# A change to a kernel

A Trainium2 kernel in raw Bass. Each change is traced through the code before it is run; then its result is given, and at the end why.

## The inputs

From the reference program:

~~~python
kernel_name = 'mk_audio_tower_d2_tok_audfeat1024_r4_9b015f'
~~~

The reference program's inputs, by name, type and shape:

~~~text
x: float32 [64, 125, 128]
L0_tok_w1: float32 [512, 1024]
L0_tok_b1: float32 [512]
L0_tok_w2: float32 [256, 512]
L0_tok_b2: float32 [256]
L0_tok_ln1_s: float32 [2, 256]
L0_tok_ln1_b: float32 [2, 256]
L0_tok_wq: float32 [2, 256, 256]
L0_tok_bq: float32 [2, 256]
L0_tok_wk: float32 [2, 256, 256]
L0_tok_bk: float32 [2, 256]
L0_tok_wv: float32 [2, 256, 256]
L0_tok_bv: float32 [2, 256]
L0_tok_wo: float32 [2, 256, 256]
L0_tok_bo: float32 [2, 256]
L0_tok_ln2_s: float32 [2, 256]
L0_tok_ln2_b: float32 [2, 256]
L0_tok_ffw1: float32 [2, 64, 256]
L0_tok_ffb1: float32 [2, 64]
L0_tok_ffw2: float32 [2, 256, 64]
L0_tok_ffb2: float32 [2, 256]
L0_attn_W_dq: float32 [128, 256]
L0_attn_W_uq: float32 [256, 128]
L0_attn_W_dkv: float32 [128, 256]
L0_attn_W_uk: float32 [256, 128]
L0_attn_W_uv: float32 [256, 128]
L0_attn_W_o: float32 [256, 256]
L0_ffn_w1: float32 [1024, 256]
L0_ffn_b1: float32 [1024]
L0_ffn_w2: float32 [256, 1024]
L0_ffn_b2: float32 [256]
L1_attn_in_proj_w: float32 [2, 1024, 256]
L1_attn_in_proj_b: float32 [2, 1024]
L1_attn_conv_w: float32 [2, 512, 1, 5]
L1_attn_conv_b: float32 [2, 512]
L1_attn_x_proj_w: float32 [2, 96, 512]
L1_attn_dt_proj_w: float32 [2, 512, 64]
L1_attn_dt_proj_b: float32 [2, 512]
L1_attn_A_log: float32 [2, 512, 16]
L1_attn_D: float32 [2, 512]
L1_attn_out_proj_w: float32 [2, 256, 512]
L1_attn_out_proj_b: float32 [2, 256]
L1_attn_norm_w: float32 [2, 256]
L1_attn_norm_f_w: float32 [256]
L1_ffn_w_router: float32 [256]
L1_ffn_W1: float32 [256, 1024]
L1_ffn_b1: float32 [1024]
L1_ffn_W2: float32 [1024, 256]
L1_ffn_b2: float32 [256]
~~~

## The kernel

This version passes the check below. Parts that the changes do not touch are left out, as marked.

~~~python
from contextlib import ExitStack
import concourse.bass as bass
from concourse import mybir
F32 = mybir.dt.float32
BF16 = mybir.dt.bfloat16
ALU = mybir.AluOpType
ACT = mybir.ActivationFunctionType
AX = mybir.AxisListType.X
RMAX = bass.bass_isa.ReduceOp.max
P = 128
SEQS, T, D = 64, 16, 256
TOKENS = SEQS * T
GROUP = 512
GROUPS = TOKENS // GROUP
TILES = GROUP // P
DT = D // P
EPS = 1e-5
TOK_EPS = 1e-12
LAYERS = 2
MLP_IN, MLP_HID = 1024, 512
TOK_HEADS, TOK_DK = 8, 32
TOK_FF = D // 4
MLA_HEADS, MLA_HS, LATENT = 16, 16, 128
FFN = 1024
# ... lines 25 to 30 stand in the diff
class Steps:
    def __init__(self, eng, sem):
        self.eng, self.sem, self.n = eng, sem, 0
    def step(self, ins):
        ins.then_inc(self.sem, 1)
        self.n += 1
        return self.n
    def settle(self):
        if self.n:
            self.eng.wait_ge(self.sem, self.n)
def named(mem, names):
    names = names.split()
    return dict(zip(names, mem.pool[:len(names)], strict=True))
def end_block(nc, mem):
    nc.gpsimd.sem_clear(mem.numbers)
    nc.all_engine_barrier()
class Arena:
    def __init__(self, tensor, size):
        self.tensor, self.size, self.at = tensor, size, 0
    def take(self, *shape, dtype=F32, rows=P):
# ... lines 51 to 53 left out
        words = n if dtype == F32 else (n + 1) // 2
        view = self.tensor[0:rows, self.at:self.at + words]
        self.at += words
        assert self.at <= self.size, (self.at, self.size)
        if dtype != F32:
# ... lines 59 to 64 left out
def spread(ap, axis, n):
    shape = list(ap.shape)
    shape.insert(axis, n)
    return ap.unsqueeze(axis).broadcast_to(shape)
# ... lines 69 to 73 left out
        ins = v.bn_aggr(mv[:, t, :], stats[:, t, :])
# ... lines 75 to 78 left out
def norm_rstd(pool, own, var, rstd, minus_half, eps, rstd_ready, n):
# ... lines 80 to 82 left out
    pool.tensor_tensor(rstd, rstd, minus_half, ALU.pow).then_inc(rstd_ready, 1)
    pool.wait_ge(rstd_ready, n)
def norm_apply(v, src, mv, rstd, z, z_ready):
    for t in range(TILES):
        v.tensor_scalar(z[:, t, :], src[:, t, :], mv[:, t, 0:1], rstd[:, t:t + 1],
                        ALU.subtract, ALU.mult).then_inc(z_ready, 1)
def turn_tiles(pe, z, ident, banks, turned):
    for f in range(DT):
        for t in range(TILES):
            ins = pe.transpose(banks[:, f, t * P:(t + 1) * P], z[:, t, f * P:(f + 1) * P], ident)
        ins.then_inc(turned, 1)
def token_mlp(nc, ctx, mem, dram):
# ... lines 95 to 97 left out
    KT, HT = MLP_IN // P, MLP_HID // P
# ... lines 99 to 105 left out
    ps, res = mem.ps, mem.res
    with nc.Block() as block:
        @block.sync
        def _(sp):
            for k in range(KT):
                sp.dma_start(w1[:, k, :], dram["tok_w1"][:, k, :]).then_inc(slices[k], 16)
                sp.dma_start(x[:, k, :], dram["tok_x"][:, k, :]).then_inc(slices[k], 16)
        @block.scalar
        def _(act):
            act.dma_start(mem.consts, dram["consts"]).then_inc(s["small"], 16)
            act.dma_start(b1, dram["tok_b1"]).then_inc(s["small"], 16)
            act.dma_start(b2, dram["tok_b2"]).then_inc(s["small"], 16)
            act.dma_start(w2, dram["tok_w2"]).then_inc(s["small"], 16)
            act.wait_ge(s["small"], 64)
            for g in range(GROUPS):
                for m in range(HT):
                    act.wait_ge(s["hid_sum"], g * HT + m + 1)
                    act.activation(hid[:, g, m, :], ps[:, 4 * g + m, :], ACT.Relu,
                                   bias=b1[:, m:m + 1]).then_inc(s["hid_ready"], 1)
        @block.tensor
        def _(pe):
# ... lines 127 to 146 left out
        def _(v):
            v.wait_ge(s["small"], 64)
            for g in range(GROUPS):
                for h in range(2):
                    v.wait_ge(s["out_sum"], 2 * g + h + 1)
                    t = TILES * g + 2 * h
                    v.tensor_tensor(res[:, t:t + 2, :],
                                    ps[:, 4 * g + h, :].rearrange("p (t d) -> p t d", t=2),
                                    spread(b2, 1, 2), ALU.add).then_inc(s["out_ready"], 1)
# ... lines 156 to 165 left out
    cols = a.take(16)
    rows = a.take(2, D)
    stats, mv, rstd = a.take(GROUPS, TILES, 6), a.take(GROUPS, TILES, 2), a.take(GROUPS, TILES)
    z, hT = a.take(GROUPS, TILES, D), a.take(GROUPS, DT, GROUP)
# ... lines 170 to 175 left out
    ps, res = mem.ps, mem.res
    SCALE = TOK_DK ** -0.5
    def tiles_of(g):
        return res[:, TILES * g:TILES * (g + 1), :]
# ... lines 180 to 184 left out
            def _(sp):
                sp.dma_start(cols, dram["enc_cols"][layer, :, :]).then_inc(s["cols_in"], 16)
                sp.dma_start(wqkv, dram["enc_wqkv"][layer, :, :, :]).then_inc(s["qkv_in"], 16)
                sp.dma_start(rows, dram["enc_rows"][layer, :, :, :]).then_inc(s["rows_in"], 16)
                sp.dma_start(wo, dram["enc_wo"][layer, :, :, :]).then_inc(s["wo_in"], 16)
                sp.dma_start(ff1, dram["enc_ff1"][layer, :, :, :]).then_inc(s["ff_in"], 16)
                sp.dma_start(ff2, dram["enc_ff2"][layer, :, :]).then_inc(s["ff_in"], 16)
            @block.gpsimd
            def _(pool):
                own = Steps(pool, s["p_own"])
# ... lines 195 to 209 left out
                own = Steps(v, s["v_own"])
# ... lines 211 to 304 left out
                        turn_tiles(pe, z[:, g], mem.ident, ps[:, 4 * g + 2 * j:4 * g + 2 * j + 2, :], s["turned"])
# ... lines 306 to 372 left out
    own.step(v.tensor_reduce(out, src, AX, ALU.max, apply_absolute_value=True))
# ... lines 374 to 382 left out
def latent_attention_and_ffn(nc, ctx, mem, dram):
# ... lines 384 to 397 left out
    stats, mv, rstd = a.take(GROUPS, TILES, 6), a.take(GROUPS, TILES, 2), a.take(GROUPS, TILES)
    z, hT = a.take(GROUPS, TILES, D), a.take(GROUPS, DT, GROUP)
# ... lines 400 to 408 left out
    most, alls, scale, inverse = a.take(4), a.take(4), a.take(4), a.take(4)
# ... lines 410 to 415 left out
    ps, res, h = mem.ps, mem.res, mem.h
    SCALE = MLA_HS ** -0.5
    M = FFN // P
    def flat(ap):
        return ap.rearrange("p a b -> p (a b)")
    def tiles_of(g):
        return res[:, TILES * g:TILES * (g + 1), :]
    def two_tiles(g, b):
        return ps[:, 4 * g + b, :].rearrange("p (t d) -> p t d", t=2)
    with nc.Block() as block:
        @block.sync
        def _(sp):
            sp.dma_start(w, dram["mla"]).then_inc(s["mla_in"], 16)
            sp.dma_start(w1, dram["ffn_w1"]).then_inc(s["ffn_in"], 16)
            sp.dma_start(w2, dram["ffn_w2"]).then_inc(s["ffn_in"], 16)
            sp.dma_start(b1, dram["ffn_b1"]).then_inc(s["ffn_in"], 16)
            sp.dma_start(b2, dram["ffn_b2"]).then_inc(s["ffn_in"], 16)
        @block.gpsimd
        def _(pool):
            own = Steps(pool, s["p_own"])
# ... lines 436 to 466 left out
            own = Steps(v, s["v_own"])
# ... lines 468 to 569 left out
        def _(act):
# ... lines 571 to 599 left out
            for g in range(GROUPS):
                for m in range(M):
                    act.wait_ge(s["a_sum"], M * g + m + 1)
                    act.activation(hidden[:, g, m, :], ps[:, 4 * g + m % 4, :], ACT.Gelu,
                                   bias=b1s[:, m:m + 1], scale=prod[:, 0:1]).then_inc(s["a"], 1)
        @block.tensor
        def _(pe):
# ... lines 607 to 621 left out
                    turn_tiles(pe, z[:, g], mem.ident, ps[:, 4 * g:4 * g + 2, :], s["turned"])
# ... lines 623 to 649 left out
            for g in range(GROUPS):
                pe.wait_ge(s["v"], 2 * (g + 1))
                for t in range(TILES):
                    for f in range(DT):
                        for e in range(2):
                            col = t * P + (2 * f + e) * 32
                            for i in range(4):
                                for r in range(4):
                                    at = slice(t * P + 32 * i, t * P + 32 * i + 32)
# ... lines 659 to 663 left out
            for pair in range(2):
                for g in range(GROUPS):
# ... lines 666 to 668 left out
                    for t in (2 * pair, 2 * pair + 1):
                        for f in range(DT):
                            for e in range(2):
                                col = t * P + (2 * f + e) * 32
                                for r in range(4):
                                    head = 8 * f + 2 * r + e
                                    for i in range(4):
                                        rows_i = slice(32 * i, 32 * i + 32)
# ... lines 677 to 681 left out
                    ins.then_inc(s["o_sum"], 1)
# ... lines 683 to 694 left out
            for g in range(GROUPS):
                pe.wait_ge(s["a_q"], g + 1)
                for t in range(TILES):
                    for k in range(M):
                        ins = pe.matmul(ps[:, 4 * g + t // 2, (t % 2) * D:(t % 2 + 1) * D],
                                        hq[:, g, k, t * P:(t + 1) * P], w2q[:, k, :],
                                        start=(k == 0), stop=(k == M - 1))
# ... lines 702 to 1001 stand in the diff
    M = FFN // P
    a = mem.fresh()
    w1, w2 = a.take(DT, FFN), a.take(M, D)
    b1 = a.take(M)
    rows = a.take(3, D)
    squares, rstd = a.take(GROUPS, TILES), a.take(GROUPS, TILES)
    stats, mv = a.take(GROUPS, TILES, 6), a.take(GROUPS, TILES, 2)
    first, z, hT = a.take(GROUPS, TILES, D), a.take(GROUPS, TILES, D), a.take(GROUPS, DT, GROUP)
    score = a.take(GROUPS, TILES)
    each, seen, tmp, tied = (a.take(GROUPS, TILES, T) for _ in range(4))
    mine, rank, expo, weight = (a.take(GROUPS, TILES) for _ in range(4))
    hidden = a.take(GROUPS, M, GROUP)
    biased = a.take(GROUPS, TILES, D)
    ps, res, h = mem.ps, mem.res, mem.h
    def tiles_of(x, g):
        return x[:, TILES * g:TILES * (g + 1), :]
    with nc.Block() as block:
        @block.sync
        def _(sp):
            sp.dma_start(rows, dram["mod_rows"]).then_inc(s["small_in"], 16)
            sp.dma_start(b1, dram["mod_b1"]).then_inc(s["small_in"], 16)
            sp.dma_start(w1, dram["mod_w1"]).then_inc(s["w1_in"], 16)
            sp.dma_start(w2, dram["mod_w2"]).then_inc(s["w2_in"], 16)
            for g in range(GROUPS):
                sp.wait_ge(s["done"], TILES * (g + 1))
                out = dram["out"][g * GROUP:(g + 1) * GROUP, :].rearrange("(t p) d -> p t d", p=P)
                sp.dma_start(out, tiles_of(res, g)).then_inc(s["stored"], 16)
            sp.wait_ge(s["stored"], 16 * GROUPS)
        @block.gpsimd
        def _(pool):
            own = Steps(pool, s["p_own"])
            for g in range(GROUPS):
                pool.wait_ge(s["squares"], TILES * (g + 1))
# ... lines 1035 to 1037 left out
                pool.tensor_tensor(rstd[:, g], rstd[:, g], mem.minus_half, ALU.pow).then_inc(s["rstd"], 1)
                pool.wait_ge(s["rstd"], g + 1)
# ... lines 1040 to 1042 left out
            for g in range(GROUPS):
                pool.wait_ge(s["z"], TILES * (g + 1))
                pool.tensor_tensor(tiles_of(res, g), tiles_of(res, g), z[:, g], ALU.add).then_inc(s["x_added"], 1)
                pool.wait_ge(s["x_added"], g + 1)
        @block.scalar
        def _(act):
            for g in range(GROUPS):
                for t in range(TILES):
                    act.activation(z[:, g, t, :], h[:, TILES * g + t, :], ACT.Square,
                                   accum_out=squares[:, g, t:t + 1]).then_inc(s["squares"], 1)
            for g in range(GROUPS):
                for f in range(DT):
                    act.wait_ge(s["turned"], DT * g + f + 1)
                    act.activation(hT[:, g, f, :], ps[:, 4 * g + f, :], ACT.Copy).then_inc(s["hT"], 1)
            for g in range(GROUPS):
                act.wait_ge(s["minus"], g + 1)
                act.activation(expo[:, g], mine[:, g], ACT.Exp, scale=-1.0).then_inc(s["expo"], 1)
            act.wait_ge(s["small_in"], 32)
            for g in range(GROUPS):
                for m in range(M):
                    act.wait_ge(s["a_sum"], M * g + m + 1)
                    act.activation(hidden[:, g, m, :], ps[:, 4 * g + m % 4, :], ACT.Gelu_apprx_tanh,
                                   bias=b1[:, m:m + 1]).then_inc(s["a"], 1)
        @block.vector
        def _(v):
            own = Steps(v, s["v_own"])
            v.wait_ge(s["small_in"], 32)
            for g in range(GROUPS):
                v.wait_ge(s["rstd"], g + 1)
# ... lines 1072 to 1129 left out
                turn_tiles(pe, z[:, g], mem.ident, ps[:, 4 * g:4 * g + 2, :], s["turned"])
# ... lines 1131 to 1156 left out
def audio_tower(nc, dram):
    with ExitStack() as ctx:
        size = 53200
        tensor = ctx.enter_context(nc.sbuf_tensor("arena", [P, size], F32))
        ps = ctx.enter_context(nc.psum_tensor("banks", [P, 8, 512], F32))
        a = Arena(tensor, size)
        consts = a.take(CONSTS)
        mem = Memory()
        mem.ps, mem.consts = ps, consts
        mem.res = a.take(GROUPS * TILES, D)
        mem.h = a.take(GROUPS * TILES, D)
        at = 0
# ... lines 1169 to 1172 left out
        mem.ident, mem.same_seq, mem.causal, mem.parity, mem.minus_half, mem.seq_block, mem.slot, mem.before = parts
# ... lines 1174 to 1178 left out
        mem.fresh = fresh
        mem.pool = [ctx.enter_context(nc.semaphore(f"count{n}")) for n in range(SEMAPHORES)]
        mem.numbers = range(mem.pool[0].num, mem.pool[-1].num + 1)
        assert len(mem.numbers) == SEMAPHORES
        for block in BLOCKS:
# ... lines 1184 to 1192 left out
    step = np.arange(T)[None, :]
# ... lines 1194 to 1270 left out
~~~

## The check

Each version is built for the chip and then run in the instruction-level simulator with its race detector on. The run must end, and the outputs must be finite and agree with the reference within bounds. A version can fail by a data race, a semaphore race, a deadlock, NaN or inf, wrong values, a read of memory that it has not written, or a refusal by the build. The simulator fills memory that was never written with NaN and refuses most reads of bytes that still belong to an earlier tile. The race detector takes semaphore waits and drains, with what follows from them, as order. Queue order serves between TensorE's matmuls and transposes, except in the row-tile case below; on another engine it does not order a compute instruction's write after an earlier compute instruction's read, whatever the distance. It also counts as data races, when nothing orders them, two engines on one PSUM bank and 32-partition quadrant, reads included; two matmuls from different row tiles of one tiling mode into one bank and quadrant; and two Pool instructions in which different Q7 cores both read or both write the same 16 partitions, the cores being counted from each operand's start partition. A wait on an engine's compute instruction covers its earlier compute instructions. Most reads of SBUF or PSUM bytes last written under another tensor's name are refused, padding included.

## Change 1, to the kernel above

~~~diff
--- before.py
+++ after.py
@@ -25,6 +25,9 @@
 SEMAPHORES = 64
 ROUND = 12582912.0
 INNER, STATE, RANK, CONV = 512, 16, 64, 5
+KT = INNER // P
+CH, NC = 4, STATE // 4
+CHUNKS = NC * KT
 TOP = 8
 class Memory:
     pass
@@ -702,300 +705,368 @@
                     if t % 2:
                         ins.then_inc(s["f_sum"], 1)
     end_block(nc, mem)
+def mamba_plan():
+    SCANS, C = LAYERS * GROUPS, CHUNKS
+    jobs = []
+    for n in range(SCANS):
+        base = C * (n - 1)
+        at = {"norm": 5, "xs0": 6, "xs1": 6, "conv0": 7, "gate0": 8, "conv1": 9, "xproj": 10, "dt0": 11,
+              "dt1": 11, "gate1": 12}
+        first = {"norm": 0, "xs0": 1, "xs1": 2, "conv0": 3, "conv1": 4, "gate0": 5, "gate1": 6, "xproj": 7,
+                 "dt0": 8, "dt1": 9}
+        for what, p in at.items():
+            where = base + p if n else first[what] - 100
+            jobs.append((where, 0, (what.rstrip("01"), n, int(what[-1]) if what[-1] in "01" else 0)))
+        jobs.append((C * (n + 1) + 1, 0, ("out", n, 0)))
+        for part in range(NC):
+            q = NC * n + part
+            start = KT * q
+            for r, lead in enumerate((5, 4, 4, 3) if part else (4, 3, 3, 2)):
+                jobs.append((start - lead if q else -50, 1 + r, ("rows", q, r)))
+    jobs.sort()
+    slot = {job: k % 2 for k, (_, _, job) in enumerate(jobs)}
+    order = [job for _, _, job in jobs]
+    place = {job: p for p, _, job in jobs}
+    def with_chunks(items):
+        items = items + [(c, 10 ** 9, ("chunk", c, 0)) for c in range(C * SCANS)]
+        return [job for _, _, job in sorted(items)]
+    def later(p, by):
+        return p if p < 0 else p + by
+    tensor = with_chunks([(p, k, job) for k, (p, _, job) in enumerate(jobs)])
+    scalar, vector = [], []
+    for k, job in enumerate(order):
+        p, (what, n, _) = place[job], job
+        if what == "norm":
+            scalar.append((later(p, 1), k, ("square", n, 0)))
+            vector.append((p, k, ("z", n, 0)))
+        if what == "dt" and job[2] == 1:
+            vector.append((later(p, 2), k, ("delta", n, 0)))
+        if what in ("xproj", "out"):
+            vector.append((later(p, 1 if what == "xproj" else 2), k, job))
+        else:
+            scalar.append((later(p, 3), k, job))
+    for n in range(SCANS):
+        vector.append((C * (n + 1) + (1 if n < SCANS - 1 else 0), -1, ("y", n, 0)))
+    return tensor, with_chunks(scalar), with_chunks(vector), slot, order
 def mamba_layers(nc, ctx, mem, dram):
-    s = named(mem, """cols_in in_in x_in dt_in out_in rows_in sel_in zeroed diag
-        a_exp a_neg squares rstd z turned hT xs_sum xs gate_sum gate conv_sum u x_sum x bc3
-        dt_sum dt_free soft delta du bc_sum bc decay scanned weighted reduced y_free y
-        o_sum bo_added h_out v_own p_own""")
-    KT = INNER // P
-    CH, NC = 4, STATE // 4
+    s = named(mem, """cols_in in_in x_in dt_in out_in sel_in zeroed diag a_exp a_neg squares rstd z
+        turned hT xs_sum xs gate_sum gate conv_sum u x_sum x bc3 dt_sum dt_free soft delta du bc_sum bc
+        decay scanned weighted reduced y_free y o_sum bo_added h_out v_own p_own""")
     PAD = (CONV - 1) // 2
     SEQ = GROUP // T
+    SCANS = LAYERS * GROUPS
     a = mem.fresh()
     w_in = a.take(DT, 2 * INNER)
     w_conv = a.take(KT * CONV, P)
     w_x = a.take(KT, RANK + 2 * STATE)
     w_dt = a.take(INNER, rows=RANK)
     w_out = a.take(KT, D)
-    cols = a.take(48)
-    b_in, b_conv, b_dt, skip, w_norm, taps = (cols[:, 0:8], cols[:, 8:12], cols[:, 12:16], cols[:, 16:20],
-                                              cols[:, 20:22], cols[:, 24:44])
-    decay_log, decay_exp, decay_rate = a.take(KT, STATE), a.take(KT, STATE), a.take(KT, STATE)
-    b_out = a.take(D)
-    squares, rstd = a.take(GROUPS, TILES), a.take(GROUPS, TILES)
+    cols = a.take(LAYERS, 48)
+    decay_rate = a.take(LAYERS, KT, STATE)
+    b_out = a.take(LAYERS, D)
+    squares, rstd = a.take(SCANS, TILES), a.take(SCANS, TILES)
     select = a.take(2 * STATE, P, dtype=BF16, rows=96)
     zh = a.take(4, GROUP)
     z = zh[:, 0:2, :].rearrange("p a (t d) -> p (a t) d", d=D)
     hT = zh[:, 2:4, :]
     soft = zh
     padded = a.take(KT, SEQ, T + 2 * PAD)
-    u, gate = a.take(GROUPS, KT, GROUP), a.take(GROUPS, KT, GROUP)
-    delta, du = a.take(GROUPS, KT, GROUP), a.take(GROUPS, KT, GROUP)
+    u, gate = a.take(2, KT, GROUP), a.take(2, KT, GROUP)
+    delta, du = a.take(2, KT, GROUP), a.take(2, KT, GROUP)
     xd = a.take(GROUP, rows=96)
-    bc3 = a.take(GROUPS, GROUP, dtype=BF16, rows=96)
+    bc3 = a.take(2, GROUP, dtype=BF16, rows=96)
     rest = a.take(GROUP, rows=96)
     middle = a.take(GROUP, dtype=BF16, rows=96)
     bc = a.take(2, 2 * CH, GROUP)
     decay, work = a.take(2, CH, GROUP), a.take(2, CH, GROUP)
     ps, h = mem.ps, mem.h
-    CHUNKS = NC * KT
+    for_tensor, for_scalar, for_vector, slot, jobs = mamba_plan()
     def flat(ap):
         return ap.rearrange("p a b -> p (a b)")
     def steps_of(ap):
         return ap.rearrange("p (b t) -> p b t", t=T)
-    def tiles_of(g):
+    def tiles_of(n):
+        g = n % GROUPS
         return h[:, TILES * g:TILES * (g + 1), :]
-    PREPARE = ["norm", "xs", "gate", "conv", "xproj", "dt"]
-    BEFORE = {1: [("norm", 1)], 2: [("rows", 1), ("xs", 1)], 3: [("gate", 1)], 5: [("conv", 1)], 6: [("rows", 2)],
-              7: [("xproj", 1)], 8: [("dt", 1)], 10: [("rows", 3)], 14: [("rows", 4)], 17: [("y", 0)],
-              18: [("rows", 5)], 19: [("out", 0)], 22: [("rows", 6)], 26: [("rows", 7)]}
-    ORDER = [(p, 0) for p in PREPARE] + [("rows", 0)]
-    for c in range(GROUPS * CHUNKS):
-        ORDER += BEFORE.get(c, []) + [("chunk", c)]
-    ORDER += [("y", 1), ("out", 1)]
-    with nc.Fori(0, LAYERS) as layer:
-        with nc.Block() as block:
-            @block.sync
-            def _(sp):
-                sp.dma_start(cols, dram["mam_cols"][layer, :, :]).then_inc(s["cols_in"], 16)
-                sp.dma_start(decay_log, dram["mam_alog"][layer, :, :, :]).then_inc(s["cols_in"], 16)
-                sp.dma_start(w_in, dram["mam_in"][layer, :, :, :]).then_inc(s["in_in"], 16)
-                sp.dma_start(w_x, dram["mam_x"][layer, :, :, :]).then_inc(s["x_in"], 16)
-                sp.dma_start(w_dt, dram["mam_dt"][layer, :, :]).then_inc(s["dt_in"], 16)
-                sp.dma_start(select, dram["select"]).then_inc(s["sel_in"], 16)
-                sp.dma_start(b_out, dram["mam_bo"][layer, :, :]).then_inc(s["rows_in"], 16)
-                sp.dma_start(w_out, dram["mam_out"][layer, :, :, :]).then_inc(s["out_in"], 16)
-            @block.gpsimd
-            def _(pool):
-                own = Steps(pool, s["p_own"])
-                def scale_rows(g):
-                    pool.wait_ge(s["squares"], TILES * (g + 1))
-                    own.step(pool.tensor_scalar(rstd[:, g], squares[:, g], 1.0 / D, EPS, ALU.mult, ALU.add))
+    def banks(job):
+        return ps[:, 4 + 2 * slot[job]:6 + 2 * slot[job], :]
+    def column(n, at):
+        return cols[:, n // GROUPS, at:at + 1]
+    B_IN, B_CONV, B_DT, SKIP, W_NORM, TAPS = 0, 8, 12, 16, 20, 24
+    def emptied(job):
+        what, n, half = job
+        return {"norm": (s["hT"], DT * (n + 1)), "xs": (s["xs"], KT * n + 2 * half + 2),
+                "gate": (s["gate"], KT * n + 2 * half + 2), "conv": (s["u"], KT * n + 2 * half + 2),
+                "xproj": (s["x"], n + 1), "dt": (s["dt_free"], KT * n + 2 * half + 2),
+                "rows": (s["bc"], CH * n + half + 1), "out": (s["h_out"], 2 * (n + 1))}[what]
+    with nc.Block() as block:
+        @block.sync
+        def _(sp):
+            for l in range(LAYERS):
+                last = GROUPS * l
+                sp.dma_start(cols[:, l, :], dram["mam_cols"][l, :, :]).then_inc(s["cols_in"], 16)
+                sp.dma_start(decay_rate[:, l], dram["mam_alog"][l, :, :, :]).then_inc(s["cols_in"], 16)
+                sp.dma_start(b_out[:, l, :], dram["mam_bo"][l, :, :]).then_inc(s["cols_in"], 16)
+                if l == 0:
+                    sp.dma_start(w_in, dram["mam_in"][l, :, :, :]).then_inc(s["in_in"], 16)
+                    sp.dma_start(select, dram["select"]).then_inc(s["sel_in"], 16)
+                if l:
+                    sp.wait_ge(s["x_sum"], last)
+                sp.dma_start(w_x, dram["mam_x"][l, :, :, :]).then_inc(s["x_in"], 16)
+                if l:
+                    sp.wait_ge(s["dt_sum"], KT * last)
+                sp.dma_start(w_dt, dram["mam_dt"][l, :, :]).then_inc(s["dt_in"], 16)
+                if l:
+                    sp.wait_ge(s["gate_sum"], KT * last)
+                    sp.wait_ge(s["xs_sum"], KT * last)
+                    sp.dma_start(w_in, dram["mam_in"][l, :, :, :]).then_inc(s["in_in"], 16)
+                    sp.wait_ge(s["o_sum"], 2 * last)
+                sp.dma_start(w_out, dram["mam_out"][l, :, :, :]).then_inc(s["out_in"], 16)
+        @block.gpsimd
+        def _(pool):
+            own = Steps(pool, s["p_own"])
+            def scale_rows(n):
+                pool.wait_ge(s["squares"], TILES * (n + 1))
+                own.step(pool.tensor_scalar(rstd[:, n], squares[:, n], 1.0 / D, EPS, ALU.mult, ALU.add))
+                own.settle()
+                pool.tensor_tensor(rstd[:, n], rstd[:, n], mem.minus_half, ALU.pow).then_inc(s["rstd"], 1)
+                pool.wait_ge(s["rstd"], n + 1)
+            def diagonals(l):
+                pool.wait_ge(s["cols_in"], 48 * (l + 1))
+                pool.tensor_tensor(w_conv, spread(mem.ident, 1, KT * CONV),
+                                   spread(cols[:, l, TAPS:TAPS + KT * CONV], 2, P), ALU.mult).then_inc(s["diag"], 1)
+                pool.wait_ge(s["diag"], l + 1)
+            for n in range(SCANS):
+                scale_rows(n)
+                if n == 0:
+                    own.step(pool.memset(padded, 0.0))
                     own.settle()
-                    pool.tensor_tensor(rstd[:, g], rstd[:, g], mem.minus_half, ALU.pow).then_inc(s["rstd"], 1)
-                    pool.wait_ge(s["rstd"], g + 1)
-                scale_rows(0)
-                own.step(pool.memset(padded, 0.0))
-                own.settle()
-                pool.wait_ge(s["cols_in"], 32)
-                pool.tensor_tensor(w_conv, spread(mem.ident, 1, KT * CONV), spread(taps, 2, P),
-                                   ALU.mult).then_inc(s["diag"], 1)
-                pool.wait_ge(s["diag"], 1)
-                own.step(pool.memset(decay, 0.0))
-                own.settle()
-                for g in range(GROUPS):
-                    if g:
-                        scale_rows(g)
-                    pool.wait_ge(s["rows_in"], 16)
-                    pool.wait_ge(s["z"], TILES * (g + 1))
-                    pool.tensor_tensor(tiles_of(g), tiles_of(g), spread(b_out, 1, TILES),
-                                       ALU.add).then_inc(s["bo_added"], 1)
-                    pool.wait_ge(s["bo_added"], g + 1)
-            @block.scalar
-            def _(act):
-                act.wait_ge(s["cols_in"], 32)
-                for what, n in ORDER:
-                    g = n
-                    if what == "norm":
-                        if g:
-                            act.wait_ge(s["delta"], g)
-                        for t in range(TILES):
-                            act.activation(z[:, t, :], h[:, TILES * g + t, :], ACT.Square,
-                                           accum_out=squares[:, g, t:t + 1]).then_inc(s["squares"], 1)
-                        for f in range(DT):
-                            act.wait_ge(s["turned"], DT * g + f + 1)
-                            act.activation(hT[:, f, :], ps[:, 4 + f, :], ACT.Identity, bias=0.0,
-                                           scale=w_norm[:, f:f + 1]).then_inc(s["hT"], 1)
-                    if what == "xs":
-                        act.wait_ge(s["p_own"], 2)
-                        for m in range(KT):
-                            act.wait_ge(s["xs_sum"], KT * g + m + 1)
-                            act.activation(padded[:, m, :, PAD:PAD + T], steps_of(ps[:, 4 + m, :]), ACT.Identity,
-                                           bias=b_in[:, m:m + 1]).then_inc(s["xs"], 1)
-                    if what == "gate":
-                        for m in range(KT):
-                            act.wait_ge(s["gate_sum"], KT * g + m + 1)
-                            act.activation(gate[:, g, m, :], ps[:, 4 + m, :], ACT.Silu,
-                                           bias=b_in[:, KT + m:KT + m + 1]).then_inc(s["gate"], 1)
-                    if what == "conv":
-                        for m in range(KT):
-                            act.wait_ge(s["conv_sum"], KT * g + m + 1)
-                            act.activation(u[:, g, m, :], ps[:, 4 + m, :], ACT.Silu,
-                                           bias=b_conv[:, m:m + 1]).then_inc(s["u"], 1)
-                    if what == "dt":
-                        if g == 0:
-                            act.activation(decay_exp, decay_log, ACT.Exp).then_inc(s["a_exp"], 1)
-                        for m in range(KT):
-                            act.wait_ge(s["dt_sum"], KT * g + m + 1)
-                            act.activation(soft[:, m, :], ps[:, 4 + m, :], ACT.Abs, bias=b_dt[:, m:m + 1])\
-                               .then_inc(s["soft"], 1)
-                            act.activation(delta[:, g, m, :], ps[:, 4 + m, :], ACT.Relu,
-                                           bias=b_dt[:, m:m + 1]).then_inc(s["dt_free"], 1)
-                        act.wait_ge(s["soft"], (KT + 2) * g + KT)
+                    diagonals(0)
+                    own.step(pool.memset(decay, 0.0))
+                    own.settle()
+                if n % GROUPS == GROUPS - 1 and n < SCANS - 1:
+                    pool.wait_ge(s["conv_sum"], KT * (n + 1))
+                    diagonals(n // GROUPS + 1)
+                pool.wait_ge(s["z"], TILES * (n + 1))
+                pool.tensor_tensor(tiles_of(n), tiles_of(n), spread(b_out[:, n // GROUPS, :], 1, TILES),
+                                   ALU.add).then_inc(s["bo_added"], 1)
+                pool.wait_ge(s["bo_added"], n + 1)
+        @block.scalar
+        def _(act):
+            act.wait_ge(s["cols_in"], 48)
+            for job in for_scalar:
+                what, n, half = job
+                b = n % 2
+                if what == "square":
+                    if n >= 2:
+                        act.wait_ge(s["h_out"], 2 * (n - 1))
+                    if n:
+                        act.wait_ge(s["delta"], n)
+                    for t in range(TILES):
+                        act.activation(z[:, t, :], tiles_of(n)[:, t, :], ACT.Square,
+                                       accum_out=squares[:, n, t:t + 1]).then_inc(s["squares"], 1)
+                if what == "norm":
+                    act.wait_ge(s["cols_in"], 48 * (n // GROUPS + 1))
+                    act.wait_ge(s["turned"], DT * (n + 1))
+                    for f in range(DT):
+                        act.activation(hT[:, f, :], banks(job)[:, f, :], ACT.Identity, bias=0.0,
+                                       scale=column(n, W_NORM + f)).then_inc(s["hT"], 1)
+                if what == "xs":
+                    act.wait_ge(s["p_own"], 2)
+                    for i in range(2):
+                        m = 2 * half + i
+                        act.wait_ge(s["xs_sum"], KT * n + m + 1)
+                        act.activation(padded[:, m, :, PAD:PAD + T], steps_of(banks(job)[:, i, :]), ACT.Identity,
+                                       bias=column(n, B_IN + m)).then_inc(s["xs"], 1)
+                if what == "gate":
+                    for i in range(2):
+                        m = 2 * half + i
+                        act.wait_ge(s["gate_sum"], KT * n + m + 1)
+                        act.activation(gate[:, b, m, :], banks(job)[:, i, :], ACT.Silu,
+                                       bias=column(n, B_IN + KT + m)).then_inc(s["gate"], 1)
+                if what == "conv":
+                    for i in range(2):
+                        m = 2 * half + i
+                        act.wait_ge(s["conv_sum"], KT * n + m + 1)
+                        act.activation(u[:, b, m, :], banks(job)[:, i, :], ACT.Silu,
+                                       bias=column(n, B_CONV + m)).then_inc(s["u"], 1)
+                if what == "dt":
+                    if half == 0 and n % GROUPS == 0:
+                        l = n // GROUPS
+                        act.activation(flat(decay_rate[:, l]), flat(decay_rate[:, l]), ACT.Exp).then_inc(s["a_exp"], 1)
+                    for i in range(2):
+                        m = 2 * half + i
+                        act.wait_ge(s["dt_sum"], KT * n + m + 1)
+                        act.activation(soft[:, m, :], banks(job)[:, i, :], ACT.Abs, bias=column(n, B_DT + m))\
+                           .then_inc(s["soft"], 1)
+                        act.activation(delta[:, b, m, :], banks(job)[:, i, :], ACT.Relu,
+                                       bias=column(n, B_DT + m)).then_inc(s["dt_free"], 1)
+                    if half == 1:
+                        act.wait_ge(s["soft"], (KT + 2) * n + KT)
                         act.activation(flat(soft), flat(soft), ACT.Exp, scale=-1.0).then_inc(s["soft"], 1)
-                        act.wait_ge(s["soft"], (KT + 2) * g + KT + 1)
+                        act.wait_ge(s["soft"], (KT + 2) * n + KT + 1)
                         act.activation(flat(soft), flat(soft), ACT.Ln, bias=1.0).then_inc(s["soft"], 1)
-                    if what == "rows":
-                        if n >= 2:
-                            act.wait_ge(s["weighted"], KT * (n - 1))
-                        for j in range(2 * CH):
-                            act.wait_ge(s["bc_sum"], 2 * CH * n + j + 1)
-                            act.activation(bc[:, n % 2, j, :], ps[:, 4 + j % 4, :], ACT.Copy).then_inc(s["bc"], 1)
-                    if what == "chunk":
-                        g, part, m = n // CHUNKS, n % CHUNKS // KT, n % KT
-                        act.wait_ge(s["delta"], g + 1)
-                        if n == 0:
-                            act.wait_ge(s["a_neg"], 1)
-                            act.wait_ge(s["p_own"], 3)
-                        if n >= 2:
-                            act.wait_ge(s["scanned"], n - 1)
-                        for j in range(CH):
-                            state = CH * part + j
-                            act.activation(steps_of(decay[:, n % 2, j, :])[:, :, 1:T],
-                                           steps_of(delta[:, g, m, :])[:, :, 1:T], ACT.Exp,
-                                           scale=decay_rate[:, m, state:state + 1]).then_inc(s["decay"], 1)
-            @block.vector
-            def _(v):
-                own = Steps(v, s["v_own"])
-                v.wait_ge(s["cols_in"], 32)
-                for what, n in ORDER:
-                    g = n
-                    if what == "norm":
-                        v.wait_ge(s["rstd"], g + 1)
-                        for t in range(TILES):
-                            v.tensor_scalar(z[:, t, :], h[:, TILES * g + t, :], rstd[:, g, t:t + 1], None,
-                                            ALU.mult).then_inc(s["z"], 1)
-                    if what == "xproj":
-                        lo, mid, hi = slice(0, 32), slice(32, 64), slice(64, 96)
-                        v.wait_ge(s["x_sum"], g + 1)
-                        v.tensor_copy(xd, ps[0:96, 4, :]).then_inc(s["x"], 1)
-                        v.wait_ge(s["x"], g + 1)
-                        own.step(v.tensor_copy(bc3[hi, g, :], xd[hi, :]))
-                        own.settle()
-                        own.step(v.tensor_tensor(rest[hi, :], xd[hi, :], bc3[hi, g, :], ALU.subtract))
-                        own.settle()
-                        own.step(v.tensor_copy(middle[hi, :], rest[hi, :]))
-                        own.settle()
-                        own.step(v.tensor_tensor(rest[hi, :], rest[hi, :], middle[hi, :], ALU.subtract))
-                        own.step(v.tensor_copy(bc3[mid, g, :], middle[hi, :]))
-                        own.settle()
-                        v.tensor_copy(bc3[lo, g, :], rest[hi, :]).then_inc(s["bc3"], 1)
-                    if what == "dt":
-                        if g == 0:
-                            v.wait_ge(s["a_exp"], 1)
-                            v.tensor_scalar(flat(decay_rate), flat(decay_exp), -1.0, None, ALU.mult).then_inc(s["a_neg"], 1)
-                        v.wait_ge(s["soft"], (KT + 2) * (g + 1))
-                        v.wait_ge(s["dt_free"], KT * (g + 1))
-                        v.tensor_tensor(flat(delta[:, g]), flat(delta[:, g]), flat(soft), ALU.add).then_inc(s["delta"], 1)
-                        v.wait_ge(s["delta"], g + 1)
-                        v.wait_ge(s["u"], KT * (g + 1))
-                        v.tensor_tensor(flat(du[:, g]), flat(delta[:, g]), flat(u[:, g]), ALU.mult).then_inc(s["du"], 1)
-                        v.wait_ge(s["du"], g + 1)
-                    if what == "chunk":
-                        g, part, m = n // CHUNKS, n % CHUNKS // KT, n % KT
-                        rows = bc[:, (n // KT) % 2]
-                        w = work[:, n % 2]
-                        v.wait_ge(s["bc"], 2 * CH * (n // KT + 1))
-                        if n >= 2:
-                            v.wait_ge(s["reduced"], n - 1)
-                        own.step(v.tensor_tensor(w, spread(du[:, g, m, :], 1, CH), rows[:, 0:CH, :], ALU.mult))
-                        v.wait_ge(s["decay"], CH * (n + 1))
-                        own.settle()
-                        v.tensor_tensor_scan(flat(w), flat(decay[:, n % 2]), flat(w), 0.0, ALU.mult,
-                                             ALU.add).then_inc(s["scanned"], 1)
-                        v.wait_ge(s["scanned"], n + 1)
-                        v.tensor_tensor(w, w, rows[:, CH:2 * CH, :], ALU.mult).then_inc(s["weighted"], 1)
-                    if what == "y":
-                        v.wait_ge(s["reduced"], CHUNKS * (g + 1))
-                        v.wait_ge(s["gate"], KT * (g + 1))
-                        for m in range(KT):
-                            v.scalar_tensor_tensor(du[:, g, m, :], u[:, g, m, :], skip[:, m:m + 1], ps[:, m, :],
-                                                   ALU.mult, ALU.add).then_inc(s["y_free"], 1)
-                        for m in range(KT):
-                            v.wait_ge(s["y_free"], KT * g + m + 1)
-                            v.tensor_tensor(du[:, g, m, :], du[:, g, m, :], gate[:, g, m, :],
-                                            ALU.mult).then_inc(s["y"], 1)
-                    if what == "out":
-                        v.wait_ge(s["bo_added"], g + 1)
-                        for b in range(2):
-                            v.wait_ge(s["o_sum"], 2 * g + b + 1)
-                            t = TILES * g + 2 * b
-                            v.tensor_tensor(h[:, t:t + 2, :], h[:, t:t + 2, :],
-                                            ps[:, 4 + b, :].rearrange("p (t d) -> p t d", t=2),
-                                            ALU.add).then_inc(s["h_out"], 1)
-            @block.tensor
-            def _(pe):
-                read = None
-                for what, n in ORDER:
-                    g = n
-                    if what not in ("chunk", "y") and read:
-                        pe.wait_ge(*read)
-                    if what == "norm":
-                        pe.wait_ge(s["z"], TILES * (g + 1))
-                        turn_tiles(pe, z, mem.ident, ps[:, 4:6, :], s["turned"])
-                        read = (s["hT"], DT * (g + 1))
-                    if what in ("xs", "gate"):
-                        pe.wait_ge(s["in_in"], 16)
-                        at = 0 if what == "xs" else INNER
-                        for m in range(KT):
-                            for k in range(DT):
-                                ins = pe.matmul(ps[:, 4 + m, :], w_in[:, k, at + m * P:at + (m + 1) * P],
-                                                hT[:, k, :], start=(k == 0), stop=(k == DT - 1))
-                            ins.then_inc(s["xs_sum"] if what == "xs" else s["gate_sum"], 1)
-                        read = (s["xs"] if what == "xs" else s["gate"], KT * (g + 1))
-                    if what == "conv":
-                        pe.wait_ge(s["diag"], 1)
-                        for m in range(KT):
-                            for k in range(CONV):
-                                ins = pe.matmul(ps[:, 4 + m, :], w_conv[:, CONV * m + k, :],
-                                                padded[:, m, :, k:k + T], start=(k == 0), stop=(k == CONV - 1))
-                            ins.then_inc(s["conv_sum"], 1)
-                        read = (s["u"], KT * (g + 1))
-                    if what == "xproj":
-                        pe.wait_ge(s["x_in"], 16)
+                if what == "rows":
+                    if n >= 2:
+                        act.wait_ge(s["weighted"], KT * (n - 1))
+                    act.wait_ge(s["bc_sum"], CH * n + half + 1)
+                    act.activation(bc[:, n % 2, 2 * half:2 * half + 2, :], banks(job), ACT.Copy).then_inc(s["bc"], 1)
+                if what == "chunk":
+                    g, part, m = n // CHUNKS, n % CHUNKS // KT, n % KT
+                    act.wait_ge(s["delta"], g + 1)
+                    act.wait_ge(s["a_neg"], g // GROUPS + 1)
+                    if n == 0:
+                        act.wait_ge(s["p_own"], 3)
+                    if n >= 2:
+                        act.wait_ge(s["scanned"], n - 1)
+                    for j in range(CH):
+                        state = CH * part + j
+                        act.activation(steps_of(decay[:, n % 2, j, :])[:, :, 1:T],
+                                       steps_of(delta[:, g % 2, m, :])[:, :, 1:T], ACT.Exp,
+                                       scale=decay_rate[:, g // GROUPS, m, state:state + 1]).then_inc(s["decay"], 1)
+        @block.vector
+        def _(v):
+            own = Steps(v, s["v_own"])
+            for job in for_vector:
+                what, n, _ = job
+                b = n % 2
+                if what == "z":
+                    v.wait_ge(s["rstd"], n + 1)
+                    for t in range(TILES):
+                        v.tensor_scalar(z[:, t, :], tiles_of(n)[:, t, :], rstd[:, n, t:t + 1], None,
+                                        ALU.mult).then_inc(s["z"], 1)
+                if what == "xproj":
+                    lo, mid, hi = slice(0, 32), slice(32, 64), slice(64, 96)
+                    v.wait_ge(s["x_sum"], n + 1)
+                    v.tensor_copy(xd, banks(job)[0:96, 0, :]).then_inc(s["x"], 1)
+                    v.wait_ge(s["x"], n + 1)
+                    own.step(v.tensor_copy(bc3[hi, b, :], xd[hi, :]))
+                    own.settle()
+                    own.step(v.tensor_tensor(rest[hi, :], xd[hi, :], bc3[hi, b, :], ALU.subtract))
+                    own.settle()
+                    own.step(v.tensor_copy(middle[hi, :], rest[hi, :]))
+                    own.settle()
+                    own.step(v.tensor_tensor(rest[hi, :], rest[hi, :], middle[hi, :], ALU.subtract))
+                    own.step(v.tensor_copy(bc3[mid, b, :], middle[hi, :]))
+                    own.settle()
+                    v.tensor_copy(bc3[lo, b, :], rest[hi, :]).then_inc(s["bc3"], 1)
+                if what == "delta":
+                    if n % GROUPS == 0:
+                        l = n // GROUPS
+                        v.wait_ge(s["a_exp"], l + 1)
+                        v.tensor_scalar(flat(decay_rate[:, l]), flat(decay_rate[:, l]), -1.0, None,
+                                        ALU.mult).then_inc(s["a_neg"], 1)
+                    v.wait_ge(s["soft"], (KT + 2) * (n + 1))
+                    v.wait_ge(s["dt_free"], KT * (n + 1))
+                    v.tensor_tensor(flat(delta[:, b]), flat(delta[:, b]), flat(soft), ALU.add).then_inc(s["delta"], 1)
+                    v.wait_ge(s["delta"], n + 1)
+                    v.wait_ge(s["u"], KT * (n + 1))
+                    v.tensor_tensor(flat(du[:, b]), flat(delta[:, b]), flat(u[:, b]), ALU.mult).then_inc(s["du"], 1)
+                    v.wait_ge(s["du"], n + 1)
+                if what == "chunk":
+                    g, q, m = n // CHUNKS, n // KT, n % KT
+                    rows = bc[:, q % 2]
+                    w = work[:, n % 2]
+                    v.wait_ge(s["bc"], CH * (q + 1))
+                    if n >= 2:
+                        v.wait_ge(s["reduced"], n - 1)
+                    own.step(v.tensor_tensor(w, spread(du[:, g % 2, m, :], 1, CH), rows[:, 0:CH, :], ALU.mult))
+                    v.wait_ge(s["decay"], CH * (n + 1))
+                    own.settle()
+                    v.tensor_tensor_scan(flat(w), flat(decay[:, n % 2]), flat(w), 0.0, ALU.mult,
+                                         ALU.add).then_inc(s["scanned"], 1)
+                    v.wait_ge(s["scanned"], n + 1)
+                    v.tensor_tensor(w, w, rows[:, CH:2 * CH, :], ALU.mult).then_inc(s["weighted"], 1)
+                if what == "y":
+                    v.wait_ge(s["reduced"], CHUNKS * (n + 1))
+                    v.wait_ge(s["gate"], KT * (n + 1))
+                    v.wait_ge(s["cols_in"], 48 * (n // GROUPS + 1))
+                    for m in range(KT):
+                        v.scalar_tensor_tensor(du[:, b, m, :], u[:, b, m, :], column(n, SKIP + m), ps[:, m, :],
+                                               ALU.mult, ALU.add).then_inc(s["y_free"], 1)
+                    for m in range(KT):
+                        v.wait_ge(s["y_free"], KT * n + m + 1)
+                        v.tensor_tensor(du[:, b, m, :], du[:, b, m, :], gate[:, b, m, :], ALU.mult)\
+                         .then_inc(s["y"], 1)
+                if what == "out":
+                    v.wait_ge(s["bo_added"], n + 1)
+                    for i in range(2):
+                        v.wait_ge(s["o_sum"], 2 * n + i + 1)
+                        two = tiles_of(n)[:, 2 * i:2 * i + 2, :]
+                        v.tensor_tensor(two, two, banks(job)[:, i, :].rearrange("p (t d) -> p t d", t=2),
+                                        ALU.add).then_inc(s["h_out"], 1)
+        @block.tensor
+        def _(pe):
+            for job in for_tensor:
+                what, n, half = job
+                b, l = n % 2, n // GROUPS
+                if what != "chunk" and jobs.index(job) >= 2:
+                    pe.wait_ge(*emptied(jobs[jobs.index(job) - 2]))
+                if what == "norm":
+                    pe.wait_ge(s["z"], TILES * (n + 1))
+                    turn_tiles(pe, z, mem.ident, banks(job), s["turned"])
+                if what in ("xs", "gate"):
+                    pe.wait_ge(s["in_in"], 16 * (l + 1))
+                    pe.wait_ge(s["hT"], DT * (n + 1))
+                    for i in range(2):
+                        at = (2 * half + i) * P + (0 if what == "xs" else INNER)
+                        for k in range(DT):
+                            ins = pe.matmul(banks(job)[:, i, :], w_in[:, k, at:at + P],
+                                            hT[:, k, :], start=(k == 0), stop=(k == DT - 1))
+                        ins.then_inc(s["xs_sum"] if what == "xs" else s["gate_sum"], 1)
+                if what == "conv":
+                    pe.wait_ge(s["diag"], l + 1)
+                    pe.wait_ge(s["xs"], KT * n + 2 * half + 2)
+                    for i in range(2):
+                        m = 2 * half + i
+                        for k in range(CONV):
+                            ins = pe.matmul(banks(job)[:, i, :], w_conv[:, CONV * m + k, :],
+                                            padded[:, m, :, k:k + T], start=(k == 0), stop=(k == CONV - 1))
+                        ins.then_inc(s["conv_sum"], 1)
+                if what == "xproj":
+                    pe.wait_ge(s["x_in"], 16 * (l + 1))
+                    pe.wait_ge(s["u"], KT * (n + 1))
+                    for k in range(KT):
+                        ins = pe.matmul(banks(job)[0:96, 0, :], w_x[:, k, :], u[:, b, k, :],
+                                        start=(k == 0), stop=(k == KT - 1))
+                    ins.then_inc(s["x_sum"], 1)
+                if what == "dt":
+                    pe.wait_ge(s["dt_in"], 16 * (l + 1))
+                    pe.wait_ge(s["x"], n + 1)
+                    for i in range(2):
+                        m = 2 * half + i
+                        pe.matmul(banks(job)[:, i, :], w_dt[:, m * P:(m + 1) * P], xd[0:RANK, :],
+                                  start=True, stop=True).then_inc(s["dt_sum"], 1)
+                if what == "rows":
+                    g, part = n // NC, n % NC
+                    pe.wait_ge(s["sel_in"], 16)
+                    pe.wait_ge(s["bc3"], g + 1)
+                    for i in range(2):
+                        j = 2 * half + i
+                        row = (j // CH) * STATE + CH * part + j % CH
+                        ins = pe.matmul(banks(job)[:, i, :], select[:, row, :], bc3[:, g % 2, :],
+                                        start=True, stop=True)
+                    ins.then_inc(s["bc_sum"], 1)
+                if what == "chunk":
+                    g, part, m = n // CHUNKS, n % CHUNKS // KT, n % KT
+                    if g and part == 0:
+                        pe.wait_ge(s["y_free"], KT * (g - 1) + m + 1)
+                    pe.wait_ge(s["weighted"], n + 1)
+                    for j in range(CH):
+                        ins = pe.matmul(ps[:, m, :], mem.ident, work[:, n % 2, j, :],
+                                        start=(part == 0 and j == 0), stop=(part == NC - 1 and j == CH - 1))
+                    ins.then_inc(s["reduced"], 1)
+                if what == "out":
+                    pe.wait_ge(s["out_in"], 16 * (l + 1))
+                    pe.wait_ge(s["y"], KT * (n + 1))
+                    for t in range(TILES):
                         for k in range(KT):
-                            ins = pe.matmul(ps[0:96, 4, :], w_x[:, k, :], u[:, g, k, :],
+                            ins = pe.matmul(banks(job)[:, t // 2, (t % 2) * D:(t % 2 + 1) * D],
+                                            du[:, b, k, t * P:(t + 1) * P], w_out[:, k, :],
                                             start=(k == 0), stop=(k == KT - 1))
-                        ins.then_inc(s["x_sum"], 1)
-                        read = (s["x"], g + 1)
-                    if what == "dt":
-                        pe.wait_ge(s["dt_in"], 16)
-                        for m in range(KT):
-                            pe.matmul(ps[:, 4 + m, :], w_dt[:, m * P:(m + 1) * P], xd[0:RANK, :],
-                                      start=True, stop=True).then_inc(s["dt_sum"], 1)
-                        read = (s["dt_free"], KT * (g + 1))
-                    if what == "rows":
-                        g, part = n // NC, n % NC
-                        pe.wait_ge(s["sel_in"], 16)
-                        pe.wait_ge(s["bc3"], g + 1)
-                        for j in range(2 * CH):
-                            if j >= 4:
-                                pe.wait_ge(s["bc"], 2 * CH * n + j - 3)
-                            row = (j // CH) * STATE + CH * part + j % CH
-                            pe.matmul(ps[:, 4 + j % 4, :], select[:, row, :], bc3[:, g, :],
-                                      start=True, stop=True).then_inc(s["bc_sum"], 1)
-                        read = (s["bc"], 2 * CH * (n + 1))
-                    if what == "chunk":
-                        g, part, m = n // CHUNKS, n % CHUNKS // KT, n % KT
-                        if g and part == 0:
-                            pe.wait_ge(s["y_free"], KT * (g - 1) + m + 1)
-                        pe.wait_ge(s["weighted"], n + 1)
-                        for j in range(CH):
-                            ins = pe.matmul(ps[:, m, :], mem.ident, work[:, n % 2, j, :],
-                                            start=(part == 0 and j == 0), stop=(part == NC - 1 and j == CH - 1))
-                        ins.then_inc(s["reduced"], 1)
-                    if what == "out":
-                        pe.wait_ge(s["out_in"], 16)
-                        pe.wait_ge(s["y"], KT * (g + 1))
-                        for t in range(TILES):
-                            for k in range(KT):
-                                ins = pe.matmul(ps[:, 4 + t // 2, (t % 2) * D:(t % 2 + 1) * D],
-                                                du[:, g, k, t * P:(t + 1) * P], w_out[:, k, :],
-                                                start=(k == 0), stop=(k == KT - 1))
-                            if t % 2:
-                                ins.then_inc(s["o_sum"], 1)
-                        read = (s["h_out"], 2 * (g + 1))
-        end_block(nc, mem)
+                        if t % 2:
+                            ins.then_inc(s["o_sum"], 1)
+    end_block(nc, mem)
 def mixture_of_depths(nc, ctx, mem, dram):
     s = named(mem, """small_in w1_in w2_in squares rstd first stats rstd2 z turned hT
         score spread_in score_sum minus expo weight x_added a_sum a f_sum biased done stored v_own p_own""")
~~~

### Trace

1. The diff by hunk.
   - Constants: `KT`, `CH`, `NC`, `CHUNKS` become module names with values 4, 4, 4, 16.
   - `mamba_plan` is new. It returns job lists for tensor, scalar and vector, a slot number per job, and the job order.
   - `mamba_layers` setup: `rows_in` is dropped. `cols`, `decay_rate` and `b_out` gain a layer axis, `squares` and `rstd` become four scans deep, and the ring buffers are two deep.
   - The `Fori` over layers, with its per-layer clear, goes. One block runs four scans.
   - sync: the DMAs of both layers sit in one stream. `cols_in` takes three DMAs per layer.
   - Pool: `diagonals(l)` and `scale_rows(n)`.
   - scalar, vector and tensor walk their plans. Preparation uses PSUM banks 4-5 or 6-7 by slot; banks 0-3 accumulate y.

2. Names and space. `KT = INNER // P` follows both definitions. `named` loses one name, so the 64-entry pool still suffices. Against the old takes, `cols` grows by 48 words, the decay tables shrink by 64, `b_out` grows by 256, and `squares` with `rstd` grow by 16. That is 256 words, or 1 KiB. The fixed prefix of the arena is left out, so no total can be formed. The other two-deep buffers keep their size because `GROUPS` is 2.

3. Operands. `rows` jobs copy `banks(job)`, two banks, to `bc[:, n % 2, 2 * half:2 * half + 2, :]`, so both sides are [128, 2, 512]. Each matmul writes at most 512 fp32, one bank. Pool touches only SBUF here. `decay_rate` is now exponentiated and negated in place: the `a_exp` wait precedes the negation and the `a_neg` wait precedes the chunks' use of it.

4. The first jobs. For n = 0, `where = first[what] - 100`, giving norm -100, xs0 -99, and so on to dt1 -91. The rows of q = 0 are at -50. Slots run norm 0, xs0 1, xs1 0, conv0 1. Tensor waits on `emptied` of the job two earlier, so xs1 waits for `hT` >= 2, which matches what norm's two activations give. That closes slot reuse at the start.

5. A middle trip, n = 1. Norm sits at 5, square at scalar place 6, `z` at vector place 5. Scalar chunk 5 needs `scanned` >= 4, which vector chunks 0 to 3 supply before `z` blocks vector. Tensor `xproj` at 10 needs `u` >= 8 from scalar place 12. Scalar chunk 11 before that needs `scanned` >= 10, vector chunks 0 to 9, and vector blocks in `xproj` only at place 11. Delta at vector 13 needs scalar dt at 14, reached after scalar chunk 13 with `scanned` >= 12. The steady stagger therefore advances.

6. Does the stagger survive negative places? `later` returns `p if p < 0`. For norm of scan 0, the scalar items are `(-100, 0, ("square", 0, 0))` and `(-100, 0, ("norm", 0, 0))`, with the same place and the same k = 0. `sorted(items)` then compares the names, and "norm" is below "square". Scalar thus meets norm first.

7. That norm executes `act.wait_ge(s["turned"], DT * (n + 1))`, so `turned` must reach 2. `turn_tiles` on tensor waits `z` >= 4. Vector's `z` waits `rstd` >= 1. Pool's `scale_rows(0)` waits `squares` >= 4. Only scalar's square job increments `squares`, and it stands behind norm. This cycle of four engines cannot open on any schedule, so if the run gets that far it hangs. For n = 1 the places 6 and 8 differ, so only scan 0 is affected.

8. Is anything met earlier, in the DMA stream? For l = 0, sync issues `cols`, `decay_rate` and `b_out`, each +16 on `cols_in`, then `w_in`, `select`, `w_x`, `w_dt` and `w_out` with no wait. For l = 1 the loop body starts with the same three DMAs, again +16 each on `cols_in`. The first `if l:` wait, `x_sum` >= 2, comes only after them. Six DMAs on one semaphore can be in flight, to a total of 96.

9. Scalar's first instruction is `act.wait_ge(s["cols_in"], 48)`. Can increments other than the first three meet it? The Trainium skill's DMA page says completion is not FIFO per issuing engine, and that two DMAs in flight sharing a semaphore can satisfy a wait before the earlier one has landed. So 48 may be made up partly of layer 1's increments while a layer 0 load is unfinished. No wait stands between the l = 0 wait and the l = 1 increments on either side.

10. Does some other line order them? No sync wait refers to anything scalar does before the l = 1 `cols_in` DMAs are issued. The old code waited for the exact total (32 of 32) and cleared per layer, and `token_mlp` gives each slice its own semaphore. Here the separation is gone. Pool's wait of 48 in `diagonals(0)` and the wait of 48 at norm carry the same ambiguity.

11. The other per-layer semaphores. `x_in`: layer 1's DMA waits `x_sum` >= 2, whose matmuls followed the wait for 16. `dt_in` waits `dt_sum` >= 8, `in_in` waits both `gate_sum` and `xs_sum` >= 8, and `out_in` waits `o_sum` >= 4. Each later increment is ordered after the earlier wait. `sel_in` has one DMA. Only `cols_in` is open.

12. `w_conv` for layer 1: Pool waits `conv_sum` >= KT * 2 = 8 at n = 1, after both scans of layer 0 have read the diagonals, so the rewrite is ordered. At the last scan, n = 3, `y` is placed at 64 with key -1, after chunk 63, and `out` at 65 comes later. That ending is consistent.

13. Weighing. Two faults stand: the ambiguous `cols_in` wait, and the norm-before-square cycle. Both hold on every schedule: for the `cols_in` wait the race detector judges order rather than luck, and the cycle cannot open on any schedule. In time, scalar's `cols_in` wait is its first instruction in the block, and the six DMAs are issued back to back without needing any compute. The hang shows only once all remaining work has drained, those DMA increments included. The semaphore race should therefore be reported first. If the detector passes over increments arriving after the wait is met, the deadlock follows at once.

Verdict before the run: it fails with a semaphore race (chance of passing: 2 in 100).

### Result

The version failed with a semaphore race.

~~~text
SemaphoreRace: SP (I-2797) increments semaphore 100:count0 from 48 to 64 and is not ordered after Activation (I-2858)'s wait for it >= 48, which can be met by SP (I-2789) (incremented it to 16), SP (I-2790) (incremented it to 32), SP (I-2791) (incremented it to 48) and also by SP (I-2790) (incremented it to 32), SP (I-2791) (incremented it to 48) and this update: on hardware the wait may pass after either.
~~~

## Trying a fix

Steps 8 to 10 found it: layer 1's first DMA raises cols_in (count0) from 48 to 64 while Activation's wait for 48 may still lack I-2789. Waiting on sync for layer 0's full 48 first covers the Pool and vector waits too. Steps 6 and 7's cycle is mended too.

~~~diff
--- before.py
+++ after.py
@@ -712,5 +712,5 @@
         base = C * (n - 1)
         at = {"norm": 5, "xs0": 6, "xs1": 6, "conv0": 7, "gate0": 8, "conv1": 9, "xproj": 10, "dt0": 11,
-              "dt1": 11, "gate1": 12}
+              "dt1": 11, "gate1": 10}
         first = {"norm": 0, "xs0": 1, "xs1": 2, "conv0": 3, "conv1": 4, "gate0": 5, "gate1": 6, "xproj": 7,
                  "dt0": 8, "dt1": 9}
@@ -738,5 +738,5 @@
         p, (what, n, _) = place[job], job
         if what == "norm":
-            scalar.append((later(p, 1), k, ("square", n, 0)))
+            scalar.append((later(p, 1), k - 0.5, ("square", n, 0)))
             vector.append((p, k, ("z", n, 0)))
         if what == "dt" and job[2] == 1:
@@ -805,4 +805,6 @@
             for l in range(LAYERS):
                 last = GROUPS * l
+                if l:
+                    sp.wait_ge(s["cols_in"], 48 * l)
                 sp.dma_start(cols[:, l, :], dram["mam_cols"][l, :, :]).then_inc(s["cols_in"], 16)
                 sp.dma_start(decay_rate[:, l], dram["mam_alog"][l, :, :, :]).then_inc(s["cols_in"], 16)
~~~

Layer 1's increments now follow the three counted ones, and key k - 0.5 puts square before norm. A third fault is closed: for n >= 1, dt1 wrote soft[:, 2:4], which is hT, before gate1 at 12 read it. At 10, scalar passes gate_sum at 13 before dt at 14. Recounted slot waits stay open and no space is added. The risk is an unseen order among the plans. Chance of passing: 83 in 100.

The patched version passed the check.

The run confirms the three edits together under the detector; none was tested alone, and the patched version was not run on a chip. The patch cures the fault. It gives up having layer 1's three `cols_in` loads in flight beside layer 0's three. The forecast's "dt1 wrote soft[:, 2:4], which is hT, before gate1 at 12 read it" is too firm: the two were unordered.

## Why change 1 failed

The deciding rule is that an increment a wait did not count is safe when it is ordered after the wait, or after the increments the wait counted. Sync's new wait supplies the second order; Activation's own wait may still pass later. A chip would be exposed too: a stale `cols` could feed the `w_conv` diagonals or the biases. The Trainium skill's DMA page reports such stale reads on trn2; for this kernel it is not run. Before the change the clear and barrier of `end_block` stood between the layers' loads.

The trace in hindsight. Steps 8 to 10 decided it. Recounted, steps 6 and 7 also hold. That hang was never shown by a run; the patched version removes the tie with `k - 0.5`.

The trace missed a data race, which no run showed. For n >= 1, gate1 stood at 12 after dt1 at 11. Scalar's dt1 writes `soft[:, m, :]` for m = 2, 3, which is `hT`, while gate1's matmuls may still read `hT`. It did not wait for gate1's `gate_sum`, and gate1's slot wait covered only dt0's emptying. A buffer shared under two names may be rewritten only when the write is ordered after its last reader. The old order ran gate before dt, and scalar had taken each `gate_sum` by then. The patched version restores that order with gate1 at 10.

To carry over. When a per-layer loop with a clear is flattened into one DMA stream, check for each load semaphore whether a later layer's loads can be issued while neither the earlier wait has passed nor the earlier loads' total has been reached. Several loads on one semaphore are safe if the wait takes their whole issued total, or if the later loads are ordered after the earlier wait or after the increments that it counts.
